# A change to a kernel

A Trainium2 kernel in raw Bass. Each change is traced through the code before it is run; then its result is given, and at the end why.

## The inputs

From the reference program:

~~~python
kernel_name = 'mk_early_fusion_embed_d1_tok_img768_r4_56ce98'
~~~

The reference program's inputs, by name, type and shape:

~~~text
x: float32 [8, 3, 96, 96]
x_txt: int32 [8, 128]
mask_BS_i1_0: int32 [8, 128]
L0_tok_conv_w: float32 [192, 3, 16, 16]
L0_tok_conv_b: float32 [192]
L0_tok_pos_table: float32 [1024, 192]
L0_txt_emb_word: float32 [8000, 192]
L0_txt_emb_pos: float32 [1024, 192]
L0_txt_emb_ln_s: float32 [192]
L0_txt_emb_ln_b: float32 [192]
L0_txt_Wq: float32 [4, 192, 192]
L0_txt_bq: float32 [4, 192]
L0_txt_Wk: float32 [4, 192, 192]
L0_txt_bk: float32 [4, 192]
L0_txt_Wv: float32 [4, 192, 192]
L0_txt_bv: float32 [4, 192]
L0_txt_Wo: float32 [4, 192, 192]
L0_txt_bo: float32 [4, 192]
L0_txt_ln1_s: float32 [4, 192]
L0_txt_ln1_b: float32 [4, 192]
L0_txt_W1: float32 [4, 192, 768]
L0_txt_b1: float32 [4, 768]
L0_txt_W2: float32 [4, 768, 192]
L0_txt_b2: float32 [4, 192]
L0_txt_ln2_s: float32 [4, 192]
L0_txt_ln2_b: float32 [4, 192]
L0_attn_w_q: float32 [192, 192]
L0_attn_w_k: float32 [192, 192]
L0_attn_w_v: float32 [192, 192]
L0_attn_w_o: float32 [192, 192]
L0_attn_b_o: float32 [192]
L0_ffn_in_weight: float32 [768, 192]
L0_ffn_in_bias: float32 [768]
L0_ffn_out_weight: float32 [768, 192]
~~~

## The kernel

This version passes the check below. Parts that the changes do not touch are left out, as marked.

~~~python
from contextlib import ExitStack
import numpy as np
import concourse.bass as bass
from concourse import mybir
F32 = mybir.dt.float32
F32R = mybir.dt.float32r
I32 = mybir.dt.int32
U32 = mybir.dt.uint32
ALU = mybir.AluOpType
ACT = mybir.ActivationFunctionType
AX_X = mybir.AxisListType.X
B, T, D, H, HD, L, FF = 8, 128, 192, 12, 16, 4, 768
# ... lines 13 to 15 left out
NH = N // 2
KT, KD = 2, 96
HG, R, PADH = 3, 4, 32
QKP = HG * R * PADH
FC = FF // 128
# ... lines 21 to 23 left out
PAIRS = B // 2
STEPS = L * PAIRS
W = 64
VA = HD + 1
SCALE = 0.25
MASKED = -1e30
# ... lines 30 to 36 stand in the diff
def program(nc, a_, out):
    ctx = ExitStack()
    with ctx:
# ... lines 40 to 47 left out
        ident = sb("ident", [128, 128])
# ... lines 49 to 52 left out
        wqkv = sb("wqkv", [KD + 1, KT, 2 * QKP + D])
        wo = sb("wo", [KD + 1, KT, D])
        w1 = sb("w1", [KD + 1, KT, FF])
# ... lines 56 to 60 left out
        jwo = sb("jwo", [KD + 1, KT, D])
        jw1 = sb("jw1", [KD + 1, KT, FF])
        jw2 = sb("jw2", [128, FC, D])
# ... lines 64 to 86 left out
        pair_in = sb("pair_in", [128, 2, D])
        hT = sb("hT", [KD + 1, KT, 2 * T])
# ... lines 89 to 96 left out
        mx = sb("mx", [128, 2, H])
# ... lines 98 to 124 left out
        qpad, kpad = (joint[:, (3 + 2 * i) * 2 * D:(5 + 2 * i) * 2 * D].rearrange("p (u h c d) -> p u h c d", u=2, h=H, c=2) for i in range(2))
        jva = sb("jva", [NH, 2, H, VA])
        jq_hi, jqT = (q_[:].rearrange("p g t -> p (g t)")[0:JR * PADH, 0:JG * 2 * NH].rearrange("p (g t) -> p g t", g=JG) for q_ in (q_hi, qT))
        jk_hi, jk_lo = (k_[:].rearrange("p g u r t -> p (g u r t)")[0:JR * PADH, 0:JG * JR * 2 * NH]
# ... lines 129 to 134 left out
        jatt = sb("jatt", [NH, 2, D])
        jaT = aT[:, :, 0:2 * NH]
        jz1 = sb("jz1", [NH, 2, D])
        jn1 = sb("jn1", [NH, 2, D])
        jx1T = h1T[:, :, 0:2 * NH]
        jf = f[:, :, 0:2 * NH]
# ... lines 141 to 146 stand in the diff
        s_words = sems("s_words_loaded", PAIRS)
        dma_w = {n: sem(f"s_dma_{n}") for n in ("wqkv", "wo", "ln1", "w1", "w2", "ln2")}
        ok_w = {n: sem(f"s_ok_{n}") for n in ("wqkv", "wo", "ln1", "w1", "w2", "ln2")}
# ... lines 150 to 158 left out
        s_pair_in, s_hT_ps, s_hT = sem("s_pair_in"), sem("s_hT_psum"), sem("s_hT")
        s_qk_ps, s_kh, s_qk = sem("s_qk_psum"), sem("s_qk_high"), sem("s_qk_split")
        def qk(s, hg):
            return HG * s + hg + 1
        s_v_ps, s_va = sem("s_v_psum"), sem("s_va")
        s_score, s_masked, s_max, s_centred, s_prob, s_pT_ps, s_pT, s_pv = (sem(f"s_{n}") for n in (
            "score", "masked", "max", "centred", "prob", "pT_psum", "pT", "pv"))
# ... lines 166 to 169 left out
        s_z = sems("s_z", 2)
# ... lines 171 to 173 left out
        s_up, s_gelu, s_down = sems("s_up_psum", 3), sems("s_gelu", 3), sem("s_down_psum")
# ... lines 175 to 182 left out
        s_stored = sem("s_result_stored")
        j_qdup, j_kdup, j_va = sem("j_q_doubled"), sem("j_k_doubled"), sem("j_values")
        j_qT_ps, j_kT_ps, j_qh, j_qT, j_kh, j_kl = (sem(f"j_{n}") for n in (
# ... lines 186 to 188 left out
        def half_of(b, c):
            return 2 * b + c + 1
        def nth(b, i):
            return JS * b + i + 1
        j_rden, j_att, j_aT_ps, j_aT, j_wo_ps = (sem(f"j_{n}") for n in ("rden", "att", "aT_ps", "aT", "wo_ps"))
        j_z1, j_st, j_mv, j_ve, j_rs, j_n1 = (sem(f"j_{n}") for n in ("z1", "stats", "mean_var", "var_eps", "rstd", "n1"))
        j_x1T_ps, j_x1T, j_down = (sem(f"j_{n}") for n in ("x1T_ps", "x1T", "down"))
        j_out = sem("j_out")
        j_up, j_gelu = sems("j_up", 2), sems("j_gelu", 2)
        block = ctx.enter_context(nc.Block())
        @block.sync
        def _(sp):
# ... lines 201 to 212 left out
            def load(name, l):
# ... lines 214 to 219 left out
                else:
                    dst = {"wqkv": wqkv, "wo": wo, "w1": w1}[name]
# ... lines 222 to 256 left out
            def load_heads(b):
                for j in range(3):
                    src = qkv_dram[j][bass.ds(b, 1), :].rearrange("o (h p c) -> p (o h) c", h=H, c=2 * HD)
                    sp.dma_start(raw[j].rearrange("p h u d -> p h (u d)"), src).then_inc(s_heads[j], 16)
# ... lines 261 to 266 left out
            sp.wait_ge(s_z[1], STEPS + 1)
            for i in range(3):
                sp.wait_ge(s_qkv_stored[i], 16)
            load_heads(0)
            store_qkv(2)
# ... lines 272 to 286 stand in the diff
            g = nc.gpsimd
            pool.wait_ge(s_rows, 1)
# ... lines 289 to 311 left out
            def stage(s):
                pool.wait_ge(s_hid, s + 1)
                if not isinstance(s, int) or s > 0:
                    pool.wait_ge(s_hT_ps, s)
                g.tensor_copy(pair_in[:], hid[:, bass.ds(s, 1), :, :].rearrange("p o u d -> p (o u) d")).then_inc(s_pair_in, 1)
            def rstd(which, done):
                pool.wait_ge(s_mv[which], done)
                g.tensor_tensor(ve[which][:], mv[which][:, :, 1], eps[:, 0, :], ALU.add).then_inc(s_ve[which], 1)
                pool.wait_ge(s_ve[which], done)
                g.tensor_tensor(rs[which][:], ve[which][:], neg_half[:, 0:2], ALU.pow).then_inc(s_rs[which], 1)
            def centre_steps(s, lo, hi):
                for i in range(lo, hi):
                    u, hg = i // HG, i % HG
                    pool.wait_ge(s_max, group(s, i))
                    m = mx[:, u, R * hg:R * hg + R].unsqueeze(2).to_broadcast([128, R, T])
                    g.tensor_tensor(ps[i][:], ps[i][:], m, ALU.subtract).then_inc(s_centred, 1)
            def with_bias(y):
                pool.wait_ge(s_h1, y + 1)
# ... lines 330 to 349 stand in the diff
                step(s, False, False)
            step(STEPS - 1, False, True)
            def x_rstd(p):
                for u in range(2):
                    pool.wait_ge(s_xmv[u], p + 1)
                    g.tensor_tensor(xve[u][:], xmv[u][:, :, 1], eps[0:NH, 1, :], ALU.add).then_inc(s_xve[u], 1)
# ... lines 356 to 397 left out
        def _(act):
            a = nc.scalar
            def qk_high(s, hg, first):
# ... lines 401 to 407 stand in the diff
                    i = a.activation(k_hi[rows_, hg, :, r, :], ps_[rows_, 2 * T:4 * T].rearrange("p (u t) -> p u t", u=2), ACT.Copy)
                i.then_inc(s_kh, 1)
            def values(s, first):
                act.wait_ge(s_v_ps, s + 1)
                if not first:
                    act.wait_ge(s_pv, group(s - 1, TS - 1))
                a.activation(va[:, :, :, 0:HD], M_BANK[0][:, 0:2 * D].rearrange("p (u h d) -> p u h d", u=2, h=H), ACT.Copy).then_inc(s_va, 1)
            def transposed_attention(y, first):
                act.wait_ge(s_aT_ps, y + 1)
# ... lines 417 to 428 stand in the diff
            def prob_T(s, i, first):
                act.wait_ge(s_pT_ps, group(s, i))
                if i >= 2:
                    act.wait_ge(s_pv, group(s, i - 2))
                elif not first:
# ... lines 434 to 465 stand in the diff
                step(s, False)
            step(STEPS - 1, False, last=True)
            transposed_attention(STEPS - 1, False)
            def qkv_out(p, first):
                for i in range(6):
                    act.wait_ge(s_qkv_ps, sixth(p, i))
                    if not first:
# ... lines 473 to 498 stand in the diff
                a.activation(jps[i % 4], jps[i % 4], ACT.Exp, scale=SCALE).then_inc(j_prob_s, 1)
            def j_prob_T(b, i, first):
                act.wait_ge(j_pT_ps, nth(b, i))
# ... lines 502 to 540 stand in the diff
            v.memset(ones_row[:], 1.0).then_inc(s_z[1], 1)
            v.memset(tick[:], 0.0).then_inc(j_out, 1)
            v.memset(va[:, :, :, HD:VA], 1.0)
            for t_ in (hT, aT, h1T):
# ... lines 545 to 547 left out
            v.tensor_scalar(ids_low[:], ids[:], 0, VOCAB, ALU.is_lt, ALU.mult).then_inc(s_ids_step, 1)
            dve.wait_ge(s_ids_step, 1)
            v.tensor_tensor(ids_up[:], ids[:], ids_low[:], ALU.add).then_inc(s_ids_step, 1)
# ... lines 551 to 555 left out
            for p in range(PAIRS):
# ... lines 557 to 575 left out
                v.tensor_tensor(hid[:, p, :, :], words[:, two, :], emb_ln[:, 1:2, :].to_broadcast([T, 2, D]), ALU.add).then_inc(s_hid, 1)
# ... lines 577 to 580 left out
            for c in range(2):
                dve.wait_ge(s_img_ps[c], 1)
                v.tensor_tensor(img[:, 2 * c:2 * c + 2, :], bank[c][0:IP, 0:2 * D].rearrange("p (c d) -> p c d", c=2),
                                img_pos[:].unsqueeze(1).to_broadcast([IP, 2, D]), ALU.add).then_inc(s_img[c], 1)
            def hT_copy(s, first):
# ... lines 586 to 594 stand in the diff
                    rows_ = slice(PADH * r, PADH * r + PADH)
                    i = v.tensor_tensor(k_lo[rows_, hg, :, r, :], ps_[rows_, 2 * T:4 * T].rearrange("p (u t) -> p u t", u=2),
                                        k_hi[rows_, hg, :, r, :].bitcast(F32), ALU.subtract)
                i.then_inc(s_qk, 1)
            def mask_and_max(s, i, first):
                u, hg = i // HG, i % HG
                dve.wait_ge(s_score, group(s, i))
                if not first:
                    dve.wait_ge(s_pT_ps, group(s - 1, i))
                m = mask[:, bass.ds(s, 1), u, :].to_broadcast([128, R, T])
                v.tensor_tensor(ps[i][:], S_BANK[i % 2][:, :].rearrange("p (r t) -> p r t", r=R), m, ALU.add).then_inc(s_masked, 1)
                dve.wait_ge(s_masked, group(s, i))
                v.tensor_reduce(mx[:, u, R * hg:R * hg + R], ps[i][:], AX_X, ALU.max).then_inc(s_max, 1)
            def normalise(s, first):
                dve.wait_ge(s_max, group(s, TS - 1))
                v.tensor_scalar(pad_sum[:], mx[:], 0.5 * MASKED, float(PADKEYS), ALU.is_lt, ALU.mult).then_inc(s_norm[0], 1)
                dve.wait_ge(s_norm[0], s + 1)
                dve.wait_ge(s_pv, group(s, TS - 1))
                o = O_BANK[:, 0:2 * H * VA].rearrange("p (u h d) -> p u h d", u=2, h=H)
                v.tensor_tensor(den[:], o[:, :, :, HD], pad_sum[:], ALU.add).then_inc(s_norm[1], 1)
# ... lines 615 to 619 left out
                v.tensor_tensor(att[:].rearrange("p u (h d) -> p (u h) d", h=H),
                                O_BANK[:, 0:2 * H * VA].rearrange("p (u h d) -> p (u h) d", u=2, h=H)[:, :, 0:HD],
                                rden[:].rearrange("p u h -> p (u h)").unsqueeze(2).to_broadcast([128, 2 * H, HD]), ALU.mult).then_inc(s_att, 1)
# ... lines 623 to 654 left out
            def h1T_copy(y, first):
                dve.wait_ge(s_h1T_ps, y + 1)
                if not first:
                    dve.wait_ge(s_up[2], y)
                v.tensor_copy(h1T[0:KD, :, :], M_BANK[0][0:KD, :].rearrange("p (k t) -> p k t", k=KT)).then_inc(s_h1T, 1)
            def second_sum(y):
                dve.wait_ge(s_down, y + 1)
                dve.wait_ge(s_h1b, y + 1)
                residual_stats(1, y, M_BANK[2], h1b[:])
            def second_norm(y):
# ... lines 665 to 696 stand in the diff
                i.then_inc(s_xst[u], 1)
# ... lines 698 to 743 left out
            second_norm(STEPS - 1)
            with dve.Fori(1, PAIRS) as n:
                x_pair(n)
            def j_q_split(b):
# ... lines 748 to 759 stand in the diff
                dve.wait_ge(j_score, nth(b, i))
                s_ = S_BANK[i % 2][0:NH, 0:JR * 2 * NH].rearrange("p (r t) -> p r t", r=JR)
                v.tensor_reduce(jmx[:, i, :], s_, AX_X, ALU.max).then_inc(j_max, 1)
                dve.wait_ge(j_max, JS * b + i + 1)
                if i >= 4:
                    dve.wait_ge(j_pT_ps, nth(b, i - 4))
                elif not first:
                    dve.wait_ge(j_pT_ps, nth(b - 1, i + JS - 4))
                v.tensor_tensor(jps[i % 4], s_, jmx[:, i, :].unsqueeze(2).to_broadcast([NH, JR, 2 * NH]), ALU.subtract).then_inc(j_centred, 1)
            def j_normalise(b, first):
                dve.wait_ge(j_pv, JS * (b + 1))
# ... lines 771 to 773 left out
                if not first:
                    dve.wait_ge(j_aT_ps, b)
                v.tensor_tensor(jatt[:].rearrange("p u (h d) -> p (u h) d", h=H),
                                O_BANK[0:NH, 0:2 * H * VA].rearrange("p (u h d) -> p (u h) d", u=2, h=H)[:, :, 0:HD],
# ... lines 778 to 784 stand in the diff
                    i = v.bn_stats(xst[0][:, h, :], jz1[:, h, :])
# ... lines 786 to 791 left out
            def j_norm(y, first):
                dve.wait_ge(j_mv, y + 1)
                dve.wait_ge(j_rs, y + 1)
                if not first:
                    dve.wait_ge(j_x1T_ps, y)
                for h in range(2):
                    i = v.tensor_scalar(jn1[:, h, :], jz1[:, h, :], xmv[0][:, h, 0:1], xrs[0][:, h:h + 1], ALU.subtract, ALU.mult)
                i.then_inc(j_n1, 1)
            def j_x1T_copy(y, first):
# ... lines 801 to 823 stand in the diff
                    j_k_split(b + 1, 1)
# ... lines 825 to 830 stand in the diff
            j_centre(0, 0, True)
            j_step(0, True)
            j_step(1, False, second=True)
# ... lines 834 to 841 left out
        def _(pe):
# ... lines 843 to 854 left out
            def transposed(src, dst, n, done):
                for k in range(KT):
                    for u in range(2):
                        i = t.transpose(dst[0:KD, (2 * k + u) * n:(2 * k + u + 1) * n], src[:, u, k * KD:(k + 1) * KD], ident[0:n, 0:n])
# ... lines 859 to 885 stand in the diff
                                     wqkv[0:kdim(k), k, 2 * QKP:2 * QKP + D], start=(k == 0), stop=(k == 1))
                i.then_inc(s_v_ps, 1)
            def score(s, i, first):
                u, hg = i // HG, i % HG
                if u == 0:
                    pe.wait_ge(s_qk, qk(s, hg))
                if i >= 2:
                    pe.wait_ge(s_masked, group(s, i - 2))
                elif not first:
                    pe.wait_ge(s_masked, group(s - 1, i + TS - 2))
                for part, keys in enumerate((k_hi, k_lo)):
                    m = t.matmul(S_BANK[i % 2][:, :], qT[:, hg, u * T:(u + 1) * T], keys[:, hg, u, :, :].rearrange("p r t -> p (r t)"),
                                 start=(part == 0), stop=(part == 1))
                m.then_inc(s_score, 1)
            def transpose_probs(s, i):
                pe.wait_ge(s_prob, group(s, i))
                for r in range(R):
                    m = t.transpose(T_BANK[i % 2][:, r * T:(r + 1) * T], ps[i][:, r, :], ident[:])
                m.then_inc(s_pT_ps, 1)
            def weigh(s, i, first):
                u, hg = i // HG, i % HG
                if i == 0:
                    pe.wait_ge(s_va, s + 1)
                    if not first:
                        pe.wait_ge(s_att, s)
                pe.wait_ge(s_pT, group(s, i))
                for r in range(R):
                    h = R * hg + r
                    m = t.matmul(O_BANK[:, (u * H + h) * VA:(u * H + h + 1) * VA], pT[i % 2][:, r, :], va[:, u, h, :], start=True, stop=True)
                m.then_inc(s_pv, 1)
# ... lines 916 to 928 stand in the diff
                                     start=(k == 0), stop=(k == 1))
# ... lines 930 to 935 left out
            def mlp_up(y, c):
                if c == 0:
                    pe.wait_ge(s_h1T, y + 1)
                    pe.wait_ge(ok_w["w1"], y + 1)
# ... lines 940 to 946 stand in the diff
                for c in range(3):
                    pe.wait_ge(s_gelu[c], y + 1)
# ... lines 949 to 952 left out
                i.then_inc(s_down, 1)
            def step(s, first, last=False):
                y = None if first else s - 1
                project_v(s)
                score(s, 2, first)
# ... lines 958 to 994 stand in the diff
                project_qk(0, hg)
            score(0, 0, True)
            score(0, 1, True)
# ... lines 998 to 1034 left out
                    j_project(n, u, False)
            pe.wait_ge(s_qkv_sb, 6 * PAIRS)
# ... lines 1037 to 1086 stand in the diff
                g, half = i // 2, i % 2
                if i == 0:
                    pe.wait_ge(j_qT, half_of(b, 1))
                    pe.wait_ge(j_kl, half_of(b, 1))
                if i >= 2:
                    pe.wait_ge(j_centred, nth(b, i - 2))
                elif not first:
                    pe.wait_ge(j_centred, nth(b - 1, i + JS - 2))
# ... lines 1095 to 1098 left out
            def j_transpose_probs(b, i):
                pe.wait_ge(j_prob_s, nth(b, i))
                for r in range(JR):
                    for k in range(2):
                        m = t.transpose(T_BANK[i % 2][0:NH, (2 * r + k) * NH:(2 * r + k + 1) * NH], jps[i % 4][:, r, k * NH:(k + 1) * NH], ident[0:NH, 0:NH])
                m.then_inc(j_pT_ps, 1)
            def j_weigh(b, i, first):
# ... lines 1106 to 1116 left out
            def j_step(b, first, last=False):
                y = None if first else b - 1
# ... lines 1119 to 1144 stand in the diff
                j_step(b, False)
            j_step(B - 1, False, last=True)
# ... lines 1147 to 1153 stand in the diff
    from concourse.bass_utils import run_bass_kernel_spmd
    g = {k: np.asarray(v) for k, v in inputs.items()}
# ... lines 1156 to 1167 left out
    at = np.searchsorted(np.arange(1 / 32, 1, 1 / 32, dtype=np.float32), np.arange(0, 1 - 1e-6, 1 / side, dtype=np.float32), side="right")
# ... lines 1169 to 1181 left out
        "wqkv": np.stack([np.concatenate([tiles(heads(txt("Wq")[l]), heads(txt("bq")[l])), tiles(heads(txt("Wk")[l]), heads(txt("bk")[l])),
                                          tiles(txt("Wv")[l], txt("bv")[l])], 2) for l in range(L)]),
        "wo": np.stack([tiles(txt("Wo")[l], txt("bo")[l]) for l in range(L)]),
        "w1": np.stack([tiles(txt("W1")[l], txt("b1")[l]) for l in range(L)]),
# ... lines 1186 to 1190 left out
        "jwo": tiles(g["L0_attn_w_o"].T, g["L0_attn_b_o"]),
        "jw1": tiles(g["L0_ffn_in_weight"].T, g["L0_ffn_in_bias"]),
# ... lines 1193 to 1201 left out
~~~

## The check

Each version is built for the chip and then run in the instruction-level simulator with its race detector on. The run must end, and the outputs must be finite and agree with the reference within bounds. A version can fail by a data race, a semaphore race, a deadlock, NaN or inf, wrong values, a read of memory that it has not written, or a refusal by the build. The simulator fills memory that was never written with NaN and refuses most reads of bytes that still belong to an earlier tile.

## Change 1, to the kernel above

~~~diff
--- before.py
+++ after.py
@@ -30,7 +30,6 @@
 PADKEYS = W
 EPS_TXT, EPS_JOINT = 1e-12, 1e-5
 VOCAB = 8000
-J_GELU_AT = 3
 TS = 6
 JG, JR = 4, 3
 JS = 2 * JG
@@ -141,6 +140,8 @@
         jout = sb("jout", [NH, 2, D])
         bank = [ctx.enter_context(nc.psum_tensor(f"bank{i}", [128, 512], F32)) for i in range(8)]
         S_BANK, T_BANK, O_BANK, M_BANK = bank[0:2], bank[2:4], bank[4], bank[5:8]
+        UP_AT, QK_AT = (1, 0, 2), (1, 0, 1)
+        JUP_AT, JQ_AT, JK_AT = (1, 0), (2, 1), (0, 2)
         s_ids, s_embtab, s_mask, s_patches, s_conv, s_const = (sem(f"s_{n}_loaded") for n in (
             "ids", "embtab", "mask", "patches", "conv", "const"))
         s_jw = sem("s_joint_weights_loaded")
@@ -272,15 +273,19 @@
             store_qkv(3)
             for i in range(6):
                 sp.wait_ge(s_qkv_stored[i], 16 * PAIRS)
-            with sp.Fori(1, B) as b:
-                sp.wait_ge(j_qdup, b)
-                sp.wait_ge(j_kdup, b)
-                sp.wait_ge(j_va, b)
-                load_heads(b)
+            def next_heads(b):
+                sp.wait_ge(j_qdup, b + 1)
+                sp.wait_ge(j_kdup, b + 1)
+                sp.wait_ge(j_va, b + 1)
+                load_heads(b + 1)
+            next_heads(0)
+            with sp.Fori(1, B - 1) as b:
+                next_heads(b)
                 sp.wait_ge(j_out, b + 1)
                 sp.dma_start(out[bass.ds(b - 1, 1)].rearrange("o (p u) d -> p (o u) d", u=2), jout[:]).then_inc(s_stored, 16)
-            sp.wait_ge(j_out, B + 1)
-            sp.dma_start(out[B - 1].rearrange("(p u) d -> p u d", u=2), jout[:]).then_inc(s_stored, 16)
+            for b in range(B - 2, B):
+                sp.wait_ge(j_out, b + 2)
+                sp.dma_start(out[b].rearrange("(p u) d -> p u d", u=2), jout[:]).then_inc(s_stored, 16)
             sp.wait_ge(s_stored, 16 * B)
         @block.gpsimd
         def _(pool):
@@ -330,20 +335,23 @@
                 pool.wait_ge(ok_w["w2"], y + 1)
                 g.tensor_tensor(h1b[:], h1[:], b2[:].unsqueeze(1).to_broadcast([128, 2, D]), ALU.add).then_inc(s_h1b, 1)
             def step(s, first, last):
-                centre_steps(s, 2, 3)
+                centre_steps(s, 2, 4)
                 if not first:
                     rstd(0, s)
-                centre_steps(s, 3, 4)
+                centre_steps(s, 4, 5)
                 if not first:
                     with_bias(s - 1)
-                centre_steps(s, 4, TS)
-                if not last:
-                    stage(s + 1)
+                centre_steps(s, 5, TS)
+                if not last:
+                    centre_steps(s + 1, 0, 2)
                 if not first:
                     rstd(1, s)
-                if not last:
-                    centre_steps(s + 1, 0, 2)
+                if not last and not isinstance(s, int):
+                    stage(s + 2)
+                elif not last and s + 2 < STEPS:
+                    stage(s + 2)
             stage(0)
+            stage(1)
             centre_steps(0, 0, 2)
             step(0, True, False)
             with pool.Fori(1, STEPS - 1) as s:
@@ -401,7 +409,7 @@
                 act.wait_ge(s_qk_ps, qk(s, hg))
                 if not first:
                     act.wait_ge(s_score, group(s - 1, HG + hg))
-                ps_ = M_BANK[hg % 3]
+                ps_ = M_BANK[QK_AT[hg]]
                 a.activation(q_hi[:, hg, :], ps_[:, 0:2 * T], ACT.Copy)
                 for r in range(R):
                     rows_ = slice(PADH * r, PADH * r + PADH)
@@ -417,12 +425,11 @@
                 if not first:
                     act.wait_ge(s_wo_ps, y)
                 a.activation(aT[0:KD, :, :], M_BANK[1][0:KD, :].rearrange("p (k t) -> p k t", k=KT), ACT.Copy).then_inc(s_aT, 1)
-            def gelus(y, first):
-                for c in range(3):
-                    act.wait_ge(s_up[c], y + 1)
-                    if c == 0 and not first:
-                        act.wait_ge(s_down, y)
-                    a.activation(f[:, 2 * c:2 * c + 2, :], M_BANK[(1 + c) % 3][:, :].rearrange("p (c t) -> p c t", c=2), ACT.Gelu).then_inc(s_gelu[c], 1)
+            def gelu(y, c, first=False):
+                act.wait_ge(s_up[c], y + 1)
+                if c == 0 and not first:
+                    act.wait_ge(s_down, y)
+                a.activation(f[:, 2 * c:2 * c + 2, :], M_BANK[UP_AT[c]][:, :].rearrange("p (c t) -> p c t", c=2), ACT.Gelu).then_inc(s_gelu[c], 1)
             def prob(s, i):
                 act.wait_ge(s_centred, group(s, i))
                 a.activation(ps[i][:], ps[i][:], ACT.Exp, scale=SCALE).then_inc(s_prob, 1)
@@ -434,32 +441,39 @@
                     act.wait_ge(s_pv, group(s - 1, i + TS - 2))
                 a.activation(pT[i % 2][:], T_BANK[i % 2][:, :].rearrange("p (r t) -> p r t", r=R), ACT.Copy).then_inc(s_pT, 1)
             def step(s, first, second=False, last=False):
-                prob(s, 0)
                 values(s, first)
-                prob(s, 1)
                 if not first:
                     transposed_attention(s - 1, second)
                 prob_T(s, 0, first)
+                prob_T(s, 1, first)
                 prob(s, 2)
-                prob_T(s, 1, first)
+                prob_T(s, 2, first)
                 prob(s, 3)
-                prob_T(s, 2, first)
+                prob_T(s, 3, first)
                 prob(s, 4)
-                prob_T(s, 3, first)
                 prob(s, 5)
                 if not first:
-                    gelus(s - 1, second)
+                    gelu(s - 1, 0, second)
                 prob_T(s, 4, first)
                 if not last:
                     qk_high(s + 1, 0, False)
+                if not first:
+                    gelu(s - 1, 1)
                 prob_T(s, 5, first)
                 if not last:
                     qk_high(s + 1, 1, False)
+                if not first:
+                    gelu(s - 1, 2)
+                if not last:
                     qk_high(s + 1, 2, False)
+                    prob(s + 1, 0)
+                    prob(s + 1, 1)
             act.wait_ge(s_vset, 1)
             act.wait_ge(s_pset, 1)
             for hg in range(HG):
                 qk_high(0, hg, True)
+            prob(0, 0)
+            prob(0, 1)
             step(0, True)
             step(1, False, second=True)
             with act.Fori(2, STEPS - 1) as s:
@@ -473,26 +487,27 @@
                         act.wait_ge(s_qkv_stored[i], 16 * p)
                     a.activation(qkv[i][:], bank[2 + i % 3][0:NH, 0:2 * D].rearrange("p (h d) -> p h d", h=2), ACT.Copy).then_inc(s_qkv_sb, 1)
             qkv_out(0, True)
-            gelus(STEPS - 1, False)
+            for c in range(3):
+                gelu(STEPS - 1, c)
             with act.Fori(1, PAIRS) as p:
                 qkv_out(p, False)
             def j_transposed_attention(y, first):
                 act.wait_ge(j_aT_ps, y + 1)
                 if not first:
                     act.wait_ge(j_wo_ps, y)
-                a.activation(jaT[0:KD, :, :], M_BANK[1][0:KD, 0:4 * NH].rearrange("p (k t) -> p k t", k=KT), ACT.Copy).then_inc(j_aT, 1)
+                a.activation(jaT[0:KD, :, :], M_BANK[2][0:KD, 0:4 * NH].rearrange("p (k t) -> p k t", k=KT), ACT.Copy).then_inc(j_aT, 1)
             def j_q_high(b, first):
                 for c in range(2):
                     act.wait_ge(j_qT_ps, half_of(b, c))
                     if c == 0 and not first:
                         act.wait_ge(j_score, nth(b - 1, JS - 1))
-                    a.activation(jq_hi[:, 2 * c:2 * c + 2, :], M_BANK[1 + c][0:JR * PADH, 0:4 * NH].rearrange("p (g t) -> p g t", g=2),
+                    a.activation(jq_hi[:, 2 * c:2 * c + 2, :], M_BANK[JQ_AT[c]][0:JR * PADH, 0:4 * NH].rearrange("p (g t) -> p g t", g=2),
                                  ACT.Copy).then_inc(j_qh, 1)
             def j_k_high(b, c):
                 act.wait_ge(j_kT_ps, half_of(b, c))
                 for r in range(JR):
                     rows_ = slice(PADH * r, PADH * r + PADH)
-                    i = a.activation(jk_hi[rows_, 2 * c:2 * c + 2, r, :], M_BANK[c][rows_, 0:4 * NH].rearrange("p (g t) -> p g t", g=2), ACT.Copy)
+                    i = a.activation(jk_hi[rows_, 2 * c:2 * c + 2, r, :], M_BANK[JK_AT[c]][rows_, 0:4 * NH].rearrange("p (g t) -> p g t", g=2), ACT.Copy)
                 i.then_inc(j_kh, 1)
             def j_prob(b, i):
                 act.wait_ge(j_centred, nth(b, i))
@@ -502,39 +517,53 @@
                 if i >= 2 or not first:
                     act.wait_ge(j_pv, JS * b + i - 1)
                 a.activation(jpT[i % 2], T_BANK[i % 2][0:NH, 0:JR * 2 * NH].rearrange("p (r k t) -> p r k t", r=JR, k=2), ACT.Copy).then_inc(j_pT, 1)
-            def j_gelus(y, first):
-                for c in range(2):
-                    act.wait_ge(j_up[c], y + 1)
-                    if c == 0 and not first:
-                        act.wait_ge(j_down, y)
-                    a.activation(jf[:, 3 * c:3 * c + 3, :], M_BANK[1 + c][:, 0:6 * NH].rearrange("p (c t) -> p c t", c=3), ACT.Gelu).then_inc(j_gelu[c], 1)
+            def j_gelu_of(y, c, first=False):
+                act.wait_ge(j_up[c], y + 1)
+                if c == 0 and not first:
+                    act.wait_ge(j_down, y)
+                a.activation(jf[:, 3 * c:3 * c + 3, :], M_BANK[JUP_AT[c]][:, 0:6 * NH].rearrange("p (c t) -> p c t", c=3), ACT.Gelu).then_inc(j_gelu[c], 1)
             def j_step(b, first, second=False, last=False):
-                j_prob(b, 0)
                 if not first:
                     j_transposed_attention(b - 1, second)
-                for i in range(JS):
-                    if i == J_GELU_AT and not first:
-                        j_gelus(b - 1, second)
-                    if i + 1 < JS:
-                        j_prob(b, i + 1)
-                    j_prob_T(b, i, first)
-                    if not last and i == JS - 3:
-                        j_q_high(b + 1, False)
-                    if not last and i == JS - 2:
-                        j_k_high(b + 1, 0)
+                j_prob_T(b, 0, first)
+                j_prob(b, 1)
+                j_prob(b, 2)
+                j_prob_T(b, 1, first)
+                j_prob(b, 3)
+                j_prob_T(b, 2, first)
+                j_prob(b, 4)
+                j_prob_T(b, 3, first)
+                j_prob(b, 5)
+                if not first:
+                    j_gelu_of(b - 1, 0, second)
+                j_prob_T(b, 4, first)
+                if not first:
+                    j_gelu_of(b - 1, 1)
+                j_prob(b, 6)
+                j_prob_T(b, 5, first)
+                if not last:
+                    j_q_high(b + 1, False)
+                j_prob_T(b, 6, first)
+                j_prob(b, 7)
+                if not last:
+                    j_k_high(b + 1, 0)
+                j_prob_T(b, 7, first)
                 if not last:
                     j_k_high(b + 1, 1)
+                    j_prob(b + 1, 0)
             act.wait_ge(s_pset, 3)
             j_q_high(0, True)
             j_k_high(0, 0)
             j_k_high(0, 1)
+            j_prob(0, 0)
             j_step(0, True)
             j_step(1, False, second=True)
             with act.Fori(2, B - 1) as b:
                 j_step(b, False)
             j_step(B - 1, False, last=True)
             j_transposed_attention(B - 1, False)
-            j_gelus(B - 1, False)
+            j_gelu_of(B - 1, 0)
+            j_gelu_of(B - 1, 1)
         @block.vector
         def _(dve):
             v = nc.vector
@@ -586,9 +615,9 @@
                 dve.wait_ge(s_hT_ps, s + 1)
                 if not first:
                     dve.wait_ge(s_v_ps, s)
-                v.tensor_copy(hT[0:KD, :, :], M_BANK[1][0:KD, :].rearrange("p (k t) -> p k t", k=KT)).then_inc(s_hT, 1)
+                v.tensor_copy(hT[0:KD, :, :], M_BANK[2][0:KD, :].rearrange("p (k t) -> p k t", k=KT)).then_inc(s_hT, 1)
             def qk_split(s, hg):
-                ps_ = M_BANK[hg % 3]
+                ps_ = M_BANK[QK_AT[hg]]
                 dve.wait_ge(s_kh, qk(s, hg))
                 v.scalar_tensor_tensor(qT[:, hg, :], q_hi[:, hg, :].bitcast(F32), low_rows[:, 0:1], ps_[:, 0:2 * T], ALU.mult, ALU.add)
                 for r in range(R):
@@ -665,32 +694,29 @@
                 norm_apply(1, y, ln2, hid[:, bass.ds(y + PAIRS, 1), :, :].rearrange("p o u d -> p (o u) d"), s_hid)
             def step(s, first, second=False, last=False):
                 mask_and_max(s, 2, first)
+                mask_and_max(s, 3, first)
                 if not first:
                     first_sum(s - 1)
-                mask_and_max(s, 3, first)
+                mask_and_max(s, 4, first)
                 if not first:
                     first_norm(s - 1, second)
-                mask_and_max(s, 4, first)
-                if not first:
                     h1T_copy(s - 1, second)
                 mask_and_max(s, 5, first)
                 if not last:
                     hT_copy(s + 1, False)
-                if not first:
-                    second_sum(s - 1)
-                if not last:
                     qk_split(s + 1, 0)
-                if not first:
-                    second_norm(s - 1)
-                if last:
+                    qk_split(s + 1, 1)
+                    mask_and_max(s + 1, 0, False)
+                else:
                     for u in range(2):
                         x_stats(u, u, 0)
                 normalise(s, first)
                 if not last:
-                    qk_split(s + 1, 1)
-                    mask_and_max(s + 1, 0, False)
                     qk_split(s + 1, 2)
                     mask_and_max(s + 1, 1, False)
+                if not first:
+                    second_sum(s - 1)
+                    second_norm(s - 1)
             def x_stats(u, b, n):
                 for h in range(2):
                     i = v.bn_stats(xst[u][:, h, :], x[:, bass.ds(b, 1), h, :].rearrange("p o d -> p (o d)"))
@@ -748,12 +774,12 @@
                 for c in range(2):
                     dve.wait_ge(j_qh, half_of(b, c))
                     v.scalar_tensor_tensor(jqT[:, 2 * c:2 * c + 2, :], jq_hi[:, 2 * c:2 * c + 2, :].bitcast(F32), low_rows[0:JR * PADH, 0:1],
-                                           M_BANK[1 + c][0:JR * PADH, 0:4 * NH].rearrange("p (g t) -> p g t", g=2), ALU.mult, ALU.add).then_inc(j_qT, 1)
+                                           M_BANK[JQ_AT[c]][0:JR * PADH, 0:4 * NH].rearrange("p (g t) -> p g t", g=2), ALU.mult, ALU.add).then_inc(j_qT, 1)
             def j_k_split(b, c):
                 dve.wait_ge(j_kh, half_of(b, c))
                 for r in range(JR):
                     rows_ = slice(PADH * r, PADH * r + PADH)
-                    i = v.tensor_tensor(jk_lo[rows_, 2 * c:2 * c + 2, r, :], M_BANK[c][rows_, 0:4 * NH].rearrange("p (g t) -> p g t", g=2),
+                    i = v.tensor_tensor(jk_lo[rows_, 2 * c:2 * c + 2, r, :], M_BANK[JK_AT[c]][rows_, 0:4 * NH].rearrange("p (g t) -> p g t", g=2),
                                         jk_hi[rows_, 2 * c:2 * c + 2, r, :].bitcast(F32), ALU.subtract)
                 i.then_inc(j_kl, 1)
             def j_centre(b, i, first):
@@ -778,7 +804,7 @@
                                 jrden[:].rearrange("p u h -> p (u h)").unsqueeze(2).to_broadcast([NH, 2 * H, HD]), ALU.mult).then_inc(j_att, 1)
             def j_first_sum(y):
                 dve.wait_ge(j_wo_ps, y + 1)
-                v.tensor_tensor(jz1[:], M_BANK[2][0:NH, 0:2 * D].rearrange("p (h d) -> p h d", h=2),
+                v.tensor_tensor(jz1[:], M_BANK[0][0:NH, 0:2 * D].rearrange("p (h d) -> p h d", h=2),
                                 x[:, bass.ds(y, 1), :, :].rearrange("p o h d -> p (o h) d"), ALU.add).then_inc(j_z1, 1)
                 dve.wait_ge(j_z1, y + 1)
                 for h in range(2):
@@ -801,23 +827,26 @@
                 dve.wait_ge(j_x1T_ps, y + 1)
                 if not first:
                     dve.wait_ge(j_up[1], y)
-                v.tensor_copy(jx1T[0:KD, :, :], M_BANK[0][0:KD, 0:4 * NH].rearrange("p (k t) -> p k t", k=KT)).then_inc(j_x1T, 1)
+                v.tensor_copy(jx1T[0:KD, :, :], M_BANK[2][0:KD, 0:4 * NH].rearrange("p (k t) -> p k t", k=KT)).then_inc(j_x1T, 1)
             def j_second_sum(y, first):
                 dve.wait_ge(j_down, y + 1)
                 if not first:
                     dve.wait_ge(s_stored, 16 * y)
-                v.tensor_tensor(jout[:], M_BANK[0][0:NH, 0:2 * D].rearrange("p (h d) -> p h d", h=2), jz1[:], ALU.add).then_inc(j_out, 1)
+                v.tensor_tensor(jout[:], M_BANK[1][0:NH, 0:2 * D].rearrange("p (h d) -> p h d", h=2), jz1[:], ALU.add).then_inc(j_out, 1)
             def j_step(b, first, second=False, last=False):
-                for i in range(1, JS):
-                    j_centre(b, i, first)
-                    if i == 1 and not first:
-                        j_first_sum(b - 1)
-                    if i == 2 and not first:
-                        j_norm(b - 1, second)
-                    if i == 3 and not first:
-                        j_x1T_copy(b - 1, second)
-                    if i == 6 and not first:
-                        j_second_sum(b - 1, second)
+                j_centre(b, 1, first)
+                j_centre(b, 2, first)
+                if not first:
+                    j_first_sum(b - 1)
+                j_centre(b, 3, first)
+                if not first:
+                    j_norm(b - 1, second)
+                j_centre(b, 4, first)
+                if not first:
+                    j_x1T_copy(b - 1, second)
+                j_centre(b, 5, first)
+                j_centre(b, 6, first)
+                j_centre(b, 7, first)
                 if not last:
                     j_q_split(b + 1)
                     j_k_split(b + 1, 0)
@@ -825,6 +854,8 @@
                 j_normalise(b, first)
                 if not last:
                     j_centre(b + 1, 0, False)
+                if not first:
+                    j_second_sum(b - 1, second)
             j_q_split(0)
             j_k_split(0, 0)
             j_k_split(0, 1)
@@ -859,27 +890,25 @@
                 i.then_inc(done, 1)
             def kdim(k):
                 return KD + k
-            def project_in(s, y=None):
+            def project_in(s):
                 pe.wait_ge(s_pair_in, s + 1)
-                if y is not None:
-                    pe.wait_ge(s_gelu[0], y + 1)
-                transposed(pair_in, M_BANK[1], T, s_hT_ps)
+                transposed(pair_in, M_BANK[2], T, s_hT_ps)
             def project_qk(s, hg, y=None):
                 if hg == 0:
                     pe.wait_ge(s_hT, s + 1)
                     pe.wait_ge(ok_w["wqkv"], s + 1)
-                    if y is not None:
-                        pe.wait_ge(s_gelu[2], y + 1)
-                if hg == 2 and y is not None:
-                    pe.wait_ge(s_z[1], y + 2)
+                if hg == 2:
+                    pe.wait_ge(s_qk, qk(s, 0))
+                elif y is not None:
+                    pe.wait_ge(s_gelu[hg], y + 1)
                 for j in range(2):
                     c = j * QKP + hg * 128
                     for k in range(KT):
-                        i = t.matmul(M_BANK[hg % 3][:, j * 2 * T:(j + 1) * 2 * T], wqkv[0:kdim(k), k, c:c + 128],
+                        i = t.matmul(M_BANK[QK_AT[hg]][:, j * 2 * T:(j + 1) * 2 * T], wqkv[0:kdim(k), k, c:c + 128],
                                      hT[0:kdim(k), k, :], start=(k == 0), stop=(k == 1))
                 i.then_inc(s_qk_ps, 1)
             def project_v(s):
-                pe.wait_ge(s_qk, qk(s, 0))
+                pe.wait_ge(s_qk, qk(s, 1))
                 for u in range(2):
                     for k in range(KT):
                         i = t.matmul(M_BANK[0][:, u * D:(u + 1) * D], hT[0:kdim(k), k, u * T:(u + 1) * T],
@@ -916,13 +945,12 @@
             def transpose_attention(y, last=False):
                 pe.wait_ge(s_att, y + 1)
                 if not last:
-                    pe.wait_ge(s_qk, qk(y + 1, 1))
+                    pe.wait_ge(s_qk, qk(y + 1, 2))
                 transposed(att, M_BANK[1], T, s_aT_ps)
             def project_out(y, last=False):
                 pe.wait_ge(s_aT, y + 1)
                 pe.wait_ge(ok_w["wo"], y + 1)
-                if not last:
-                    pe.wait_ge(s_qk, qk(y + 1, 2))
+                pe.wait_ge(s_z[1], y + 1)
                 for u in range(2):
                     for k in range(KT):
                         i = t.matmul(M_BANK[2][:, u * D:(u + 1) * D], aT[0:kdim(k), k, u * T:(u + 1) * T], wo[0:kdim(k), k, :],
@@ -940,7 +968,7 @@
                 for q in range(2):
                     m = 2 * c + q
                     for k in range(KT):
-                        i = t.matmul(M_BANK[(1 + c) % 3][:, q * 2 * T:(q + 1) * 2 * T], w1[0:kdim(k), k, m * 128:(m + 1) * 128],
+                        i = t.matmul(M_BANK[UP_AT[c]][:, q * 2 * T:(q + 1) * 2 * T], w1[0:kdim(k), k, m * 128:(m + 1) * 128],
                                      h1T[0:kdim(k), k, :], start=(k == 0), stop=(k == 1))
                 i.then_inc(s_up[c], 1)
             def mlp_down(y):
@@ -958,37 +986,42 @@
                 if not first:
                     transpose_attention(y)
                 transpose_probs(s, 0)
+                score(s, 3, first)
                 if not first:
                     project_out(y)
-                score(s, 3, first)
                 weigh(s, 0, first)
                 transpose_probs(s, 1)
                 score(s, 4, first)
                 weigh(s, 1, first)
                 transpose_probs(s, 2)
+                score(s, 5, first)
                 weigh(s, 2, first)
                 if not first:
                     mlp_in(y)
                 transpose_probs(s, 3)
-                score(s, 5, first)
-                if not first:
-                    for c in range(3):
-                        mlp_up(y, c)
+                if not first:
+                    mlp_up(y, 0)
+                if not last:
+                    project_in(s + 1)
                 weigh(s, 3, first)
                 transpose_probs(s, 4)
-                if not last:
-                    project_in(s + 1, y)
+                if not first:
+                    mlp_up(y, 1)
+                if not last:
+                    project_qk(s + 1, 0, y)
                 weigh(s, 4, first)
+                transpose_probs(s, 5)
+                if not first:
+                    mlp_up(y, 2)
+                if not last:
+                    project_qk(s + 1, 1, y)
+                    score(s + 1, 0, False)
+                weigh(s, 5, first)
+                if not last:
+                    project_qk(s + 1, 2)
                 if not first:
                     mlp_down(y)
-                transpose_probs(s, 5)
-                if not last:
-                    project_qk(s + 1, 0, y)
-                weigh(s, 5, first)
-                if not last:
-                    project_qk(s + 1, 1)
-                    score(s + 1, 0, False)
-                    project_qk(s + 1, 2, y)
+                if not last:
                     score(s + 1, 1, False)
             project_in(0)
             for hg in range(HG):
@@ -1037,50 +1070,60 @@
             pe.wait_ge(s_z[1], STEPS + 1)
             pe.wait_ge(s_xT[0], PAIRS)
             pe.wait_ge(s_xT[1], PAIRS)
-            def j_heads(b, y=None):
-                for pad, made, done, at in ((qpad, j_qdup, j_qT_ps, (1, 2)), (kpad, j_kdup, j_kT_ps, (0, 1))):
-                    pe.wait_ge(made, b + 1)
-                    for c in range(2):
-                        if at[c] == 0 and y is not None:
-                            pe.wait_ge(j_out, y + 2)
-                        if pad is kpad and c == 1:
-                            pe.wait_ge(j_qT, half_of(b, 0))
-                        for g in range(2):
-                            for h in range(2):
-                                h0 = JR * (2 * c + g)
-                                i = t.transpose(M_BANK[at[c]][0:JR * PADH, (2 * g + h) * NH:(2 * g + h + 1) * NH],
-                                                pad[:, h, h0:h0 + JR].rearrange("p r c d -> p (r c d)"), ident[0:NH, 0:NH])
-                        i.then_inc(done, 1)
+            def j_queries(b, y=None):
+                pe.wait_ge(j_qdup, b + 1)
+                for c in range(2):
+                    if c == 1 and y is not None:
+                        pe.wait_ge(j_gelu[0], y + 1)
+                    split_heads(qpad, c, M_BANK[JQ_AT[c]], j_qT_ps)
+            def j_keys(b, y=None):
+                pe.wait_ge(j_kdup, b + 1)
+                for c in range(2):
+                    if c == 1:
+                        pe.wait_ge(j_qT, half_of(b, 0))
+                    elif y is not None:
+                        pe.wait_ge(j_gelu[1], y + 1)
+                    split_heads(kpad, c, M_BANK[JK_AT[c]], j_kT_ps)
+            def split_heads(pad, c, dst, done):
+                for g in range(2):
+                    for h in range(2):
+                        h0 = JR * (2 * c + g)
+                        i = t.transpose(dst[0:JR * PADH, (2 * g + h) * NH:(2 * g + h + 1) * NH],
+                                        pad[:, h, h0:h0 + JR].rearrange("p r c d -> p (r c d)"), ident[0:NH, 0:NH])
+                i.then_inc(done, 1)
             def j_transpose_attention(y, last=False):
                 pe.wait_ge(j_att, y + 1)
                 if not last:
                     pe.wait_ge(j_kl, half_of(y + 1, 1))
-                transposed(jatt, M_BANK[1], NH, j_aT_ps)
+                transposed(jatt, M_BANK[2], NH, j_aT_ps)
             def j_project_out(y):
                 pe.wait_ge(j_aT, y + 1)
                 for h in range(2):
                     for k in range(KT):
-                        i = t.matmul(M_BANK[2][0:NH, h * D:(h + 1) * D], jaT[0:kdim(k), k, h * NH:(h + 1) * NH], jwo[0:kdim(k), k, :],
+                        i = t.matmul(M_BANK[0][0:NH, h * D:(h + 1) * D], jaT[0:kdim(k), k, h * NH:(h + 1) * NH], jwo[0:kdim(k), k, :],
                                      start=(k == 0), stop=(k == 1))
                 i.then_inc(j_wo_ps, 1)
             def j_mlp_in(y):
                 pe.wait_ge(j_n1, y + 1)
-                transposed(jn1, M_BANK[0], NH, j_x1T_ps)
-            def j_mlp_up(y):
-                pe.wait_ge(j_x1T, y + 1)
-                for c in range(2):
-                    for q in range(3):
-                        m = 3 * c + q
-                        for k in range(KT):
-                            i = t.matmul(M_BANK[1 + c][:, q * 2 * NH:(q + 1) * 2 * NH], jw1[0:kdim(k), k, m * 128:(m + 1) * 128],
-                                         jx1T[0:kdim(k), k, :], start=(k == 0), stop=(k == 1))
-                    i.then_inc(j_up[c], 1)
-            def j_mlp_down(y):
+                transposed(jn1, M_BANK[2], NH, j_x1T_ps)
+            def j_mlp_up(y, c):
+                if c == 0:
+                    pe.wait_ge(j_x1T, y + 1)
+                    pe.wait_ge(j_out, y + 1)
+                for q in range(3):
+                    m = 3 * c + q
+                    for k in range(KT):
+                        i = t.matmul(M_BANK[JUP_AT[c]][:, q * 2 * NH:(q + 1) * 2 * NH], jw1[0:kdim(k), k, m * 128:(m + 1) * 128],
+                                     jx1T[0:kdim(k), k, :], start=(k == 0), stop=(k == 1))
+                i.then_inc(j_up[c], 1)
+            def j_mlp_down(y, b=None):
                 pe.wait_ge(j_gelu[0], y + 1)
                 pe.wait_ge(j_gelu[1], y + 1)
+                if b is not None:
+                    pe.wait_ge(j_qT, half_of(b, 1))
                 for h in range(2):
                     for c in range(FC):
-                        i = t.matmul(M_BANK[0][0:NH, h * D:(h + 1) * D], jf[:, c, h * NH:(h + 1) * NH], jw2[:, c, :],
+                        i = t.matmul(M_BANK[1][0:NH, h * D:(h + 1) * D], jf[:, c, h * NH:(h + 1) * NH], jw2[:, c, :],
                                      start=(c == 0), stop=(c == FC - 1))
                 i.then_inc(j_down, 1)
             def j_scores(b, i, first):
@@ -1119,26 +1162,48 @@
                 j_scores(b, 1, first)
                 if not first:
                     j_transpose_attention(y)
-                for i in range(JS):
-                    j_transpose_probs(b, i)
-                    if i == 0 and not first:
-                        j_project_out(y)
-                    if i == 3 and not first:
-                        j_mlp_up(y)
-                    if i == 5 and not first:
-                        j_mlp_down(y)
-                    if i + 2 < JS:
-                        j_scores(b, i + 2, first)
-                    if i == JS - 3 and not last:
-                        j_heads(b + 1, y)
-                    if i >= 1:
-                        j_weigh(b, i - 1, first)
-                    if i == 2 and not first:
-                        j_mlp_in(y)
-                j_weigh(b, JS - 1, first)
+                j_transpose_probs(b, 0)
+                j_scores(b, 2, first)
+                if not first:
+                    j_project_out(y)
+                j_weigh(b, 0, first)
+                j_transpose_probs(b, 1)
+                j_scores(b, 3, first)
+                j_weigh(b, 1, first)
+                j_transpose_probs(b, 2)
+                j_scores(b, 4, first)
+                j_weigh(b, 2, first)
+                if not first:
+                    j_mlp_in(y)
+                j_transpose_probs(b, 3)
+                j_scores(b, 5, first)
+                if not first:
+                    j_mlp_up(y, 0)
+                j_weigh(b, 3, first)
+                j_transpose_probs(b, 4)
+                j_scores(b, 6, first)
+                if not first:
+                    j_mlp_up(y, 1)
+                j_weigh(b, 4, first)
+                j_transpose_probs(b, 5)
+                j_scores(b, 7, first)
+                if not last:
+                    j_queries(b + 1, y)
+                j_weigh(b, 5, first)
+                j_transpose_probs(b, 6)
+                if not last:
+                    j_keys(b + 1, y)
+                j_weigh(b, 6, first)
+                j_transpose_probs(b, 7)
+                if not first and not last:
+                    j_mlp_down(y, b + 1)
+                elif not first:
+                    j_mlp_down(y)
+                j_weigh(b, 7, first)
                 if not last:
                     j_scores(b + 1, 0, False)
-            j_heads(0)
+            j_queries(0)
+            j_keys(0)
             j_scores(0, 0, True)
             j_step(0, True)
             with pe.Fori(1, B - 1) as b:
@@ -1147,7 +1212,8 @@
             j_transpose_attention(B - 1, last=True)
             j_project_out(B - 1)
             j_mlp_in(B - 1)
-            j_mlp_up(B - 1)
+            for c in range(2):
+                j_mlp_up(B - 1, c)
             j_mlp_down(B - 1)
 def kernel(**inputs):
     import concourse.bacc as bacc
~~~

### Trace

1. Hunks in order.
 - Constants: `J_GELU_AT` removed; bank tables `UP_AT=(1,0,2)`, `QK_AT=(1,0,1)`, `JUP_AT=(1,0)`, `JQ_AT=(2,1)`, `JK_AT=(0,2)` added.
 - SP: `next_heads(b)` loads heads b+1; the store loop shortens, with two stores after it.
 - Pool: `centre_steps` regrouped; `stage` runs two steps ahead (`pair_in`, `s_pair_in`).
 - ACT: bank indices; `gelus` split into `gelu`; `prob(s+1,0)` and `prob(s+1,1)` move to the end of a step; joint counterparts likewise.
 - DVE: hT now read from M2; in `step`, `mask_and_max(s+1,0)` moves ahead of `normalise(s)`, and `second_sum`/`second_norm` go last; joint banks and order change.
 - PE: banks and waits of `project_in`, `project_qk`, `project_v`, `transpose_attention`, `project_out`, `mlp_up`; both step schedules rewritten.

2. SP. `next_heads(0)` waits for counts of 1 and loads heads 1. `Fori(1, 7)` gives b=1..6, loading 2..7 and storing out[0..5] at `j_out` b+1 = 2..7. The tail stores out[6] and out[7] at 8 and 9. The memset's initial `j_out` increment accounts for the offset of one, and the total stays 16*8.

3. Pool staging. `stage(1)` waits `s_hid` 2 and `s_hT_ps` 1, which `project_in(0)` gives. In step s, `stage(s + 2)` waits `s_hT_ps` s+2, given by `project_in(s+1)` of the same PE step, and `s_hid` s+3. Four counts come from the embedding and second_norm(s-2) supplies the rest one step earlier. The loop reaches s=14 and so calls `stage(16)`: does it overrun? `second_norm` writes `hid` at y+PAIRS, up to 19, so index 16 is used already, and `s_hid` 17 follows second_norm(12). It is a superfluous copy with no later PE text transpose.

4. Text PSUM, first trip s=0. Projection hg 0, 1, 2 goes to M1, M0, M1; hg 2 waits `s_qk` for hg 0. `project_v(0)` takes M0 after qk(0,1). `project_in(1)` takes M2 after hT(0) was consumed, since the first projection waited `s_hT`. `project_qk(1,0)` takes M1 with y None; `score(0,2)` has already waited qk(0,2). `project_qk(1,1)` takes M0 after `weigh(0,0)` waited `s_va`.

5. Middle trip, y=s-1. `transpose_attention` takes M1 after qk(s,2). `project_out` takes M2 after `s_z[1]` y+1, meaning second_sum(y-1) has read it. M0 carries h1T, then `mlp_up` c=1 after `s_h1T`. M2 carries hT(s+1) after the first sum, then `mlp_up` c=2, which comes behind `project_qk(s+1,0)` and its `s_hT` wait. Projections 0 and 1 wait `s_gelu[0]` and `s_gelu[1]`. `mlp_down` waits all three gelus. Every bank handover on this trip has a printed wait.

6. Could the engines block one another? ACT runs prob 5, gelu 0, prob_T 4, qk_high 0, gelu 1, prob_T 5, qk_high 1, gelu 2, qk_high 2. PE supplies up 0, hT, weigh 3, transposes 4, up 1, qk 0, weigh 4, transposes 5, up 2, qk 1, score(s+1,0), weigh 5, qk 2. Each ACT wait is met by a PE item whose own waits are earlier ACT or DVE items. Pool centres s+1 groups 0 and 1 before `rstd(1, s)`, and DVE emits those maxima before `second_sum`. No cycle shows. The weight-load waits are left out.

7. DVE step, the moved block. The new order is `qk_split(s + 1, 1)`, `mask_and_max(s + 1, 0, False)`, then `normalise(s, first)`. The former order had `normalise` before that call. The moved call ends with `v.tensor_reduce(mx[:, u, R * hg:R * hg + R], ps[i][:], AX_X, ALU.max).then_inc(s_max, 1)`: for i=0 it writes mx[:, 0, 0:3]. `normalise` begins `dve.wait_ge(s_max, group(s, TS - 1))` and then `v.tensor_scalar(pad_sum[:], mx[:], 0.5 * MASKED, ...)`, reading all of mx.

8. Is there a second mx buffer? `mx = sb("mx", [128, 2, H])` is one buffer with no step index. Does the wait cover the new write? The group counter advances six per step: with s=0, `normalise` waits `s_max` 6, while the reduce of (1,0) raises it to 7. Six was reached by `mask_and_max(0,5)`, so the wait passes with the new reduce possibly still in flight, and no Vector instruction lies between. The Trainium skill's Vector engine page states that without a semaphore the DRAIN does not make a same-engine read after write safe. The kernel itself waits in such places, as in `dve.wait_ge(s_masked, group(s, i))` ahead of its reduce. So the write of mx[:, 0, 0:3] and the read of mx are unordered, and this already happens at step 0 and again on every non-last step.

9. What of the values? Even if ordered, normalise(s) would use step s+1 maxima for three heads of u=0. That alters `pad_sum` only where one of the two pairs has fully masked rows; whether the inputs contain such rows is not printed. Wrong values are therefore possible, whereas the unordered access does not depend on data. The Pool reads of old mx are closed: the moved call waits `s_pT_ps` group(s,0), which follows prob and centre of that group.

10. `mask_and_max(s+1,1)` stays after `normalise`. It writes mx[:, 0, 3:6], and an intervening `s_norm[0]` wait has completed the mx read, so that write is ordered.

11. Joint PSUM. Queries c=0 take M2 after x1T (`j_x1T` waited by `j_mlp_up`), c=1 takes M1 after `j_gelu[0]`. Keys c=0 take M0 after `j_gelu[1]`, c=1 takes M2 after `j_qT` half 0. `j_mlp_down` takes M1 after `j_qT` half 1. Attention takes M2 after `j_kl`; `j_mlp_up` c=0 takes M1 after `j_out` y+1. jz1 is read by `j_second_sum` before the next `j_first_sum` in DVE order, with PE and ACT waits between. `j_centre(b+1,0)` still follows `j_normalise`. Nothing is found there.

12. Weighing. Banks, staging and schedules hold as far as printed. The remaining fault is the in-place `mx`: its rewrite for step s+1 precedes its read for step s with a wait one count too low. It is met in step 0 on every schedule and independent of the data, so it ranks above the value error. The forecast is a data race on mx between two Vector instructions.

Verdict before the run: it fails with a data race (chance of passing: 5 in 100).

### Result

The version failed with a data race.

~~~text
RaceCondition: Single-core race (core 0)
READ(mx) without proper synchronization with prior op WRITE(mx) which is DVE instruction #90, but this READ is only synchronized with DVE instructions through #89.
Prior Instruction I-1328 : DVE TensorReduce wait:S[s_masked]>=7 out=[dt.float32@mx_set:[[24, 128], [1, 4]]] in=[dt.float32@ps0_set:[[512, 128], [128, 4], [1, 128]]] op=AluOpType.max axis=AxisListType.X  update:S[s_max]++1
Current Instruction I-1330 : DVE TensorScalarPtr wait:S[s_max]>=6 out=[dt.float32@pad_sum_set:[[24, 128], [1, 24]]] in=[dt.float32@mx_set:[[24, 128], [1, 24]], -500000000000000000000000000000, 64] op0=AluOpType.is_lt reverse0=False op1=AluOpType.mult reverse1=False apply_transpose=False is_tensor_scalar_addr=False is_scalar_tensor_tensor=False is_tensor_tensor_scan=False negate_second_output=False  update:S[s_norm0]++1
~~~

## Trying a fix

Step 8 found it: `I-1328` (`s_masked>=7`) is DVE instruction #90, the reduce of step 1, group 0; the `pad_sum` read `I-1330` waits `s_max>=6` and, by the message, is synchronized with DVE only through #89. Hoisting only that read, with its `s_norm[0]` wait, keeps the early maximum. The printed joint order has no such slip.

~~~diff
--- before.py
+++ after.py
@@ -635,8 +635,9 @@
                 dve.wait_ge(s_masked, group(s, i))
                 v.tensor_reduce(mx[:, u, R * hg:R * hg + R], ps[i][:], AX_X, ALU.max).then_inc(s_max, 1)
-            def normalise(s, first):
+            def count_padding(s):
                 dve.wait_ge(s_max, group(s, TS - 1))
                 v.tensor_scalar(pad_sum[:], mx[:], 0.5 * MASKED, float(PADKEYS), ALU.is_lt, ALU.mult).then_inc(s_norm[0], 1)
                 dve.wait_ge(s_norm[0], s + 1)
+            def normalise(s, first):
                 dve.wait_ge(s_pv, group(s, TS - 1))
                 o = O_BANK[:, 0:2 * H * VA].rearrange("p (u h d) -> p u h d", u=2, h=H)
@@ -703,4 +704,5 @@
                     h1T_copy(s - 1, second)
                 mask_and_max(s, 5, first)
+                count_padding(s)
                 if not last:
                     hT_copy(s + 1, False)
~~~

The read of `mx` now follows the sixth maximum of step s, and its completion is awaited before group 0 of s+1 overwrites three columns. Each step, the last included, still raises `s_norm[0]` once. The new waits need only earlier DVE work, so they add no deadlock. `pad_sum` is rewritten only after the previous normalisation. The remaining risk is a second fault in the reordered schedules or in the left-out weight loads, hidden because the run stopped at step 0. Chance of passing: 77 in 100.

The patched version failed with a data race.

~~~text
RaceCondition: Single-core race (core 0)
WRITE(jz1) without proper synchronization with prior op READ(jz1) which is DVE instruction #1239, but this WRITE is only synchronized with DVE instructions through #1238.
Prior Instruction I-2184 : DVE TensorTensor wait:S[s_result_stored]>=96 out=[dt.float32@jout_set:[[384, 82], [1, 384]]] in=[dt.float32@bank6_set:[[512, 82], [1, 384]], dt.float32@jz1_set:[[384, 82], [1, 384]]] op=AluOpType.add  update:S[j_out]++1
Current Instruction I-2186 : DVE TensorTensor wait:S[j_wo_ps]>=8 out=[dt.float32@jz1_set:[[384, 82], [1, 384]]] in=[dt.float32@bank5_set:[[512, 82], [1, 384]], dt.float32@hid_set+2688:[[7680, 82], [1, 384]]] op=AluOpType.add  update:S[j_z1]++1
~~~

### A second try, on top of the first

The `mx` race is gone, and a fault it hid now shows. `I-2184` is `j_second_sum(6)`: `s_result_stored` >= 96 is 16*6. It is DVE instruction #1239 and reads `jz1`. `I-2186` is `j_first_sum(7)`: its `j_wo_ps` wait of 8 covers DVE only through #1238, and it overwrites `jz1`. The change moved `j_second_sum(b - 1, second)` to the end of `j_step`. Within the steps, `j_centre(b, 1, first)` waits its own later `j_max` before the first sum. After the last step, going by the message, no such wait intervenes. `j_out` counts the memset and then one per second sum, so `j_first_sum(y)` needs `j_out` at y + 1: 8 for y = 7. Placed in the helper, the wait covers the left-out tail without editing it.

~~~diff
--- before.py
+++ after.py
@@ -807,4 +807,5 @@
             def j_first_sum(y):
                 dve.wait_ge(j_wo_ps, y + 1)
+                dve.wait_ge(j_out, y + 1)
                 v.tensor_tensor(jz1[:], M_BANK[0][0:NH, 0:2 * D].rearrange("p (h d) -> p h d", h=2),
                                 x[:, bass.ds(y, 1), :, :].rearrange("p o h d -> p (o h) d"), ALU.add).then_inc(j_z1, 1)
~~~

For y = 7 the wait asks for 8, which `j_second_sum(6)` supplies on completing its read of `jz1`. For y = 0 the memset's count suffices, and for other y the needed sum stands earlier on the same engine, so no deadlock arises. The next `j_out` increment comes after this wait. The run had reached the joint tail, so little remains, among it the last normalisation, second sum, final stores and the value comparison. Chance of passing: 88 in 100.

The patched version passed the check.

The run confirms both repairs together; the patched version was not run on a chip. It cures both faults. The padding read's completion wait now precedes `hT_copy`, and the `j_out` wait matters only after the last `j_step`. Two statements were false: "three columns" is four, since `R` is 4, and "The printed joint order has no such slip" missed `j_second_sum` at the end of the last joint step.

## Why change 1 failed

A wait orders a read only behind the increments that it counts and the work that they show complete, and a rewrite of a single buffer must also come after the previous reader has completed. Both messages and the code give this. The Vector engine page agrees for the first pair: DRAIN does not make a same-engine read after write safe.

In the passing kernel `normalise(s, first)` stood before the next step's first maximum, so its count was the newest write. `j_second_sum` stood at `i == 6`, and `j_centre(b, 7, first)` followed with its wait on `j_max`, even in the last step.

`count_padding(s)` keeps the values of step s; an added wait for one more count would have ordered the pair yet read step s+1's maxima. The `j_out` wait makes the first sum await the preceding second sum.

On a chip the order of the `mx` pair is not guaranteed either, but a stale read would yield the right maxima, and a landed write hurts only where fully masked rows differ between the steps, which the printed code does not show. Not run.

The trace in hindsight. The forecast was right, and by the true cause: steps 7 and 8 found the pair, the counts and the first occurrence at step 0.

Step 7 is false in "it writes mx[:, 0, 0:3]", repeated in step 8: R is 4, so 0:4, as `[1, 4]` in the message shows. Step 9's "three heads" is four. Step 10's "mx[:, 0, 3:6]" is 4:8.

Step 11 is false in "with PE and ACT waits between": the printed DVE waits there are `j_score`, `j_max`, `j_pT_ps` and `j_wo_ps`, none raised by ACT; between two steps the DVE's own `j_max` is the one behind the `jz1` read. In the last `j_step` no `j_centre` follows `j_second_sum(B - 2)`, so that wait is missing there. The DVE calls after it are left out, but the second run bore the gap out, and step 11's "Nothing is found there" missed it. Step 12's "The remaining fault", which counts the `mx` pair alone, overlooks it too. The `j_out` wait in the patched version gives that order.

Step 6 rested partly on left-out lines. Its "Each ACT wait is met by a PE item whose own waits are earlier ACT or DVE items" is too wide: `prob` waits for `s_centred` and `project_in` for `s_pair_in`, both raised by Pool. Step 9's value doubt stays open.

To carry over. When a next-step producer is moved ahead of a current-step consumer of a single buffer, compare the consumer's wait count with the count after the moved write, and ask which step's values it would then read. When a consumer is moved to the end of a step, check also what follows the last step, where the next step's waits are missing.
